# A change to a kernel

A Trainium2 kernel in raw Bass. Each change is traced through the code before it is run; then its result is given, and at the end why.

## The inputs

The reference program's inputs, by name, type and shape:

~~~text
x: float32 [2, 1024, 256]
cond_1024: float32 [2, 256]
L0_cond_w_q: float32 [256, 256]
L0_cond_b_q: float32 [256]
L0_cond_w_k: float32 [256, 256]
L0_cond_b_k: float32 [256]
L0_cond_w_v: float32 [256, 256]
L0_cond_b_v: float32 [256]
L0_cond_w_o: float32 [256, 256]
L0_cond_b_o: float32 [256]
L0_cond_w_f1: float32 [256, 1024]
L0_cond_b_f1: float32 [1024]
L0_cond_w_f2: float32 [1024, 256]
L0_cond_b_f2: float32 [256]
L0_cond_w_ada: float32 [256, 1536]
L0_cond_b_ada: float32 [1536]
~~~

## The kernel

This version passes the check below. Parts that the changes do not touch are left out, as marked.

~~~python
import math
from contextlib import ExitStack
import numpy as np
import concourse.bass as bass
from concourse import mybir
F32 = mybir.dt.float32
F16 = mybir.dt.float16
I32 = mybir.dt.int32
ALU = mybir.AluOpType
ACT = mybir.ActivationFunctionType
AX_X = mybir.AxisListType.X
P = 128
B, S, D, H, FF = 2, 1024, 256, 16, 1024
HD = D // H
KD = D // P
KF = FF // P
TILES = B * S // P
TB = TILES // B
CH = 2
HG = 4
RING = 3
QW = 512
GROUPS = B * (S // QW) * (H // HG)
KT = S // P
KTU = 2
UNITS = GROUPS * KT * KTU
SUMS_LAG = 2
UT = QW // P
LAYER_UNITS = TILES // UT
LAST_ROWS = UT * (LAYER_UNITS - 1)
EPS = 1e-7
EPS2 = EPS * EPS
MAX_TANH = float(np.float32(1.0 - 1e-5))
A = math.atanh(MAX_TANH)
def _beta(a, b):
    return math.exp(math.lgamma(a) + math.lgamma(b) - math.lgamma(a + b))
C = _beta(HD / 2, 0.5) / _beta(D / 2, 0.5)
assert C * C > H and A * A / math.sqrt(HD) < 60
SH1, SC1, G1, SH2, SC2, G2 = range(6)
def _atanh_series():
    w = (0.5 - 0.5 * np.cos(np.pi * (np.arange(2000) + 0.5) / 2000)) * 9 / 49
    fit = np.polynomial.chebyshev.Chebyshev.fit(w, np.arctanh(np.sqrt(w)) / np.sqrt(w), 4)
    return [float(c) for c in fit.convert(kind=np.polynomial.Polynomial).coef]
ATANH = _atanh_series()
def group(g):
    n = H // HG
    return g // (2 * n), g // n % 2, g % n
def key_tile_order():
    first = [(g, kt) for part in (range(0, 4), range(4, 6), range(6, KT)) for g in range(2) for kt in part]
    return first + [(g, kt) for g in range(2, GROUPS) for kt in range(KT)]
ORDER = key_tile_order()
LAST = [ORDER.index((g, KT - 1)) for g in range(GROUPS)]
def timeline():
    fill = {}
    def put(unit, *jobs):
        for job in jobs:
            fill.setdefault(int(unit), []).append(job)
# ... lines 58 to 67 left out
        for kind, later in PROJ_STEPS:
# ... lines 69 to 71 left out
    def layers(v, n, d):
        for kind, each, later in LAYER_STEPS:
            for i, m in enumerate(later):
                put(n + m * d, (kind, each * v + i))
# ... lines 76 to 95 left out
EARLY = (
    (0, ("parts", 3)), (13, ("qkT", 6)), (13, ("qkT", 7)),
    (2, ("x_stats", 1)), (9, ("x_norm", 1)), (22, ("x_rstd", 1)))
PROJ_AT = (22, 46, 76, 100)
PROJ_STEPS = (
    ("u", 0), ("u_sq", 2), ("uT", 2), ("za", 5), ("zv", 5), ("zb", 7), ("split", 7), ("parts", 12))
QKT_STEPS = (21, 23)
LAYERS_AT = (72, 138, 201)
LAYERS_PACE = (1.0, 1.0, 0.9)
LAYER_STEPS = (
# ... lines 106 to 108 left out
    ("ffF", 2, (41, 43)), ("end", 1, (39,)), ("end_y", 1, (43,)), ("end_sq", 4, (49, 50, 51, 52)),
    ("end_norm", 1, (52,)), ("end_tanh", 1, (56,)))
ACC_STEPS = (6, 9)
ON_POOL = 1
TIMELINE = timeline()
SCORES, SUMS = 2, 6
BANKS = {
    "ada": lambda n: {0: SUMS, 5: SUMS + 1}.get(n, SCORES + n - 1),
    "foldT": lambda n: SUMS + n % 2, "foldF": lambda n: SUMS + n, "foldP": lambda n: SUMS, "foldB": lambda n: SUMS,
    "uT": lambda n: 0, "za": lambda n: 1, "zv": lambda n: 0, "zb": lambda n: SUMS + 1 if n < 4 else 1,
    "qT": lambda n: SCORES + 2 * (n % 2) if n < 6 else 0, "kT": lambda n: SCORES + 1 + 2 * (n % 2) if n < 6 else 1,
    "accT": lambda n: n % 2, "oT": lambda n: n % 2, "y": lambda n: n % 2, "u2T": lambda n: n % 2,
    "ffG": lambda n: n % 2, "ffF": lambda n: n % 2,
}
EARLY_TILES = {"u_first": range(0, CH), "u_rest": range(CH, TB)}
TOKEN_STEPS = ("x_rstd", "u_first", "u_rest", "u_sq", "x1_rstd", "mid", "mid_tanh", "u2_norm", "end", "end_norm",
               "end_tanh")
def uses_of_banks():
    at, count = {}, [0] * 8
    for kind, n in TIMELINE:
        for key in ("kT", "qT") if kind == "qkT" else (kind,):
            if key in BANKS:
                bank = BANKS[key](n)
                at[key, n] = (bank, count[bank])
                count[bank] += 1
    return at, count
BANK_USE, BANK_USES = uses_of_banks()
def build(nc, x, cond_t, w_ada, b_ada, w_qkv, b_qkv, w_o, b_o, w_f1, b_f1, b_f1_cols, w_f2, b_f2, out):
    with ExitStack() as ctx:
        def sb(name, shape, dt=F32):
            return ctx.enter_context(nc.sbuf_tensor(name, shape, dt))
        def sem(name):
            return ctx.enter_context(nc.semaphore(name))
        x_sb = sb("x_sb", [P, TILES, D])
        qT = sb("qT", [P, B, H // 2, S], F16)
        kT = sb("kT", [P, B, H // 2, S], F16)
        v1 = sb("v1", [P, TILES, H, HD + 1])
        probs = sb("probs", [P, RING, HG, QW])
        attn0 = sb("attn0", [P, TB, D])
        accT = sb("accT", [P, QW])
        wo_sb = sb("wo_sb", [P, KD, D])
        fg = sb("fg", [P, KD, 2 * D])
        fg_row = sb("fg_row", [P, 2 * D])
        wqkv_sb = sb("wqkv_sb", [P, KD, 3 * D])
        bqkv_sb = sb("bqkv_sb", [P, 3 * D])
        bo_sb = sb("bo_sb", [P, D])
        b2_sb = sb("b2_sb", [P, D])
        mods = sb("mods", [P, B, 6, D])
        identf = sb("identf", [P, P])
        ident = sb("ident", [P, P], F16)
        proj = sb("proj", [P, 4608])
        lay = sb("lay", [P, 2, UT, D])
        small = sb("small", [P, 698])
        u_two = proj[:, 0:512].rearrange("p (t d) -> p t d", t=CH)
        uT = proj[:, 512:1024].rearrange("p (t k m) -> p t k m", t=CH, k=KD)
        z = proj[:, 1024:2560].rearrange("p (t n) -> p t n", t=CH)
        sq = proj[:, 2560:4096].rearrange("p (t n) -> p t n", t=CH)
        q_parts = proj[:, 2560:3584].bitcast(F16).rearrange("p (h s e) -> p h s e", s=4, e=HD)
        k_parts = proj[:, 3584:4608].bitcast(F16).rearrange("p (h s e) -> p h s e", s=4, e=HD)
        q_used = qT[:].bitcast(F32)[:, 0, :, 0:D]
        sq_early = lay[:].rearrange("p i t d -> p (i t d)")[:, 0:CH * 3 * D].rearrange("p (t n) -> p t n", t=CH)
        sqs = [sq_early if c < TB // CH else sq for c in range(TILES // CH)]
        y_sb, x1 = q_used[:, 0:UT], q_used[:, UT:2 * UT]
        u2 = lay[:, 0]
        v_used = v1[:, 0:TB].rearrange("p t h e -> p (t h e)")[:, 0:UT * D]
        tTs = [lay[:, 1].rearrange("p t (k m) -> p t k m", k=KD)] + \
            [v_used.rearrange("p (t k m) -> p t k m", t=UT, k=KD)] * (LAYER_UNITS - 1)
        gz = lay[:, 1]
        pr = probs[:].rearrange("p r h q -> p (r h q)")
        w2w1 = pr[:, 0:4096].rearrange("p (f n) -> p f n", f=KF)
        b1_sb = pr[:, 4096:4096 + FF]
        ada_sb = qT[:, 1].rearrange("p h s -> p (h s)").bitcast(F32)[:, 0:3072].rearrange("p (k n) -> p k n", k=KD)
        k_later = kT[:, 1].rearrange("p h s -> p (h s)").bitcast(F32)
        u_batch = k_later[:, 0:TB * D].rearrange("p (t d) -> p t d", d=D)
        bada_sb = k_later[:, TB * D:TB * D + 6 * D]
        w1_sb = attn0[:].rearrange("p t d -> p (t d)").rearrange("p (k n) -> p k n", k=KD)
        attn1 = kT[:, 0].rearrange("p h s -> p (h s)").bitcast(F32)[:, 0:TB * D].rearrange("p (t d) -> p t d", d=D)
        attn = [attn0[:], attn1]
        dump = mods[:, 0, SH1:SC1 + 1]
        def u_of(c):
            return u_batch[:, CH * c:CH * (c + 1)] if CH * c < TB else u_two
        at = [0]
        def cols(n):
            at[0] += n
            return small[:, at[0] - n:at[0]]
# ... lines 194 to 212 left out
        wk_ps = ctx.enter_context(nc.psum_tensor("wk_ps", [P, 2, 512], F32))
        sc_ps = ctx.enter_context(nc.psum_tensor("sc_ps", [P, 2, 2, QW], F32))
        acc_ps = ctx.enter_context(nc.psum_tensor("acc_ps", [P, 2, QW], F32))
# ... lines 216 to 220 left out
        ld_qkv, ld_bqkv, ld_o, ld_bo = sem("ld_qkv"), sem("ld_bqkv"), sem("ld_o"), sem("ld_bo")
        ld_f1, ld_f2, ld_b1, ld_b1c, ld_b2 = sem("ld_f1"), sem("ld_f2"), sem("ld_b1"), sem("ld_b1c"), sem("ld_b2")
        consts = sem("consts")
        bank_full = [sem(f"bank{i}_full") for i in range(8)]
        bank_free = [sem(f"bank{i}_free") for i in range(8)]
        u_ready = sem("u_ready")
        usq_ready = sem("usq_ready")
        zsq_ready = sem("zsq_ready")
        parts_ready = sem("parts_ready")
        values_ready = sem("values_ready")
        sums_zeroed = sem("sums_zeroed")
        scores_ready = sem("scores_ready")
        probs_ready = sem("probs_ready")
        sums_done = sem("sums_done")
        acc_ready = sem("acc_ready")
        gy_ready = sem("gy_ready")
        y_ready = sem("y_ready")
        ysq_ready = sem("ysq_ready")
        u2_ready, u2sq_ready = sem("u2_ready"), sem("u2sq_ready")
# ... lines 240 to 253 left out
        r1_ready = sem("r1_ready")
        dve_chain, pool_chain, act_chain = sem("dve_chain"), sem("pool_chain"), sem("act_chain")
        block = ctx.enter_context(nc.Block())
        def full(eng, key, n):
            bank, use = BANK_USE[key, n]
            eng.wait_ge(bank_full[bank], use + 1)
            return banks[bank], bank_free[bank]
        def drained(eng, key, n):
            bank, use = BANK_USE[key, n]
            eng.wait_ge(bank_free[bank], use + 1)
        def on_pool(kind, n):
            if kind in ("x_rstd", "u_first", "u_rest", "u_sq"):
                return (kind, n) != ("x_rstd", 0)
            return kind in TOKEN_STEPS and n < ON_POOL
        def token_step(work, kind, n):
            eng, mark, link, ts, mul, add = work.eng, work.mark, work.link, work.ts, work.mul, work.add
            def mobius_norm():
                link(ts(s12, s12, EPS2, ALU.max))
                work.rsqrt(rs12, s12, ts12)
                mark(ts(r_, r_, A, ALU.mult, 1.0, ALU.min))
                link(mul(n_, s2, r_s2))
                mul(tanh_in, n_, r_).then_inc(norm_ready, 1)
            def mobius_factors(x2, tanhs):
                mark(ts(b_, x2, -1.0, ALU.mult, 1.0, ALU.add))
                mark(ts(p_, s3, 2.0, ALU.mult))
                eng.wait_ge(tanh_ready, tanhs)
                link(mul(al, tanh_out, r_s2))
                mark(mul(y2, al, al))
# ... lines 282 to 289 left out
            if kind in ("x_rstd", "x1_rstd"):
                eng.wait_ge(logs_ready, n + 1 if kind == "x_rstd" else B + n + 1)
                st, rstd = ((stats[:, TB * n:TB * (n + 1)], x_rstd[:, TB * n:TB * (n + 1)]) if kind == "x_rstd"
                            else (st1, rstd1))
# ... lines 294 to 302 left out
            elif kind in ("u_first", "u_rest"):
                tiles = slice(EARLY_TILES[kind].start, EARLY_TILES[kind].stop)
                eng.wait_ge(usq_ready, tiles.stop)
                work.clip(ru[:, tiles], usq[:, tiles], clip_t[:, tiles]).then_inc(ru_ready, 1)
            elif kind == "u_sq":
                eng.wait_ge(usq_ready, CH * (n + 1))
                drained(eng, "zb", n - 1)
                work.clip(ru[:, 0:CH], usq[:, 0:CH], clip_t[:, 0:CH]).then_inc(ru_ready, 1)
            elif kind == "mid":
                eng.wait_ge(ysq_ready, UT * (2 * n + 1))
                mobius_norm()
            elif kind == "mid_tanh":
                eng.wait_ge(dots_ready, 3 * n + 1)
                mobius_factors(x_n2[:, UT * n:UT * (n + 1)], 2 * n + 1)
            elif kind == "u2_norm":
                eng.wait_ge(u2sq_ready, UT * (n + 1))
                if n == 0:
                    eng.wait_ge(b1sq_ready, 1)
                link(work.clip(r2, usq2, clip2_t))
                eng.wait_ge(dots_ready, 3 * n + 2)
                mark(mul(d2, d2, r2))
                link(mul(r22, r2, r2))
# ... lines 325 to 331 left out
            elif kind == "end_norm":
                eng.wait_ge(ysq_ready, UT * (2 * n + 2))
                mobius_norm()
            elif kind == "end_tanh":
                eng.wait_ge(dots_ready, 3 * n + 3)
                mobius_factors(n2_1, 2 * n + 2)
        @block.sync
        def _(sp):
            sp.dma_start(x_sb[:, 0:4], x[:, 0:4]).then_inc(ld_x[0], 16)
            sp.dma_start(cond_sb, cond_t).then_inc(ld_cond, 16)
            for i in range(3):
                sp.dma_start(ada_sb[:, :, 512 * i:512 * (i + 1)], w_ada[:, :, 512 * i:512 * (i + 1)]
                             ).then_inc(ld_ada[i], 16)
            sp.dma_start(wqkv_sb[:], w_qkv).then_inc(ld_qkv, 16)
            sp.dma_start(w1_sb, w_f1).then_inc(ld_f1, 16)
            sp.dma_start(w2w1[:, :, 0:D], w_f2).then_inc(ld_f2, 16)
            for i in range(2, 4):
                sp.dma_start(x_sb[:, 4 * i:4 * i + 4], x[:, 4 * i:4 * i + 4]).then_inc(ld_x[i], 16)
            sp.dma_start(wo_sb[:], w_o).then_inc(ld_o, 16)
            for kind, n in TIMELINE:
                if kind == "end_tanh":
                    sp.wait_ge(out_ready, n + 1)
                    sp.dma_start(out[:, UT * n:UT * (n + 1)], u2).then_inc(stored, 16)
            sp.wait_ge(stored, 16 * LAYER_UNITS)
        @block.gpsimd
        def _(pool):
            n = 0
            for t in (identf, ident):
                pool.memset(t[:], 0.0).then_inc(pool_chain, 1)
                n += 1
                pool.wait_ge(pool_chain, n)
                pool.affine_select(out=t[:], in_=t[:], compare_op=ALU.not_equal, fill=1.0, base=0,
                                   pattern=[[-1, P]], channel_multiplier=1).then_inc(consts, 1)
            pool.memset(v1[:, :, :, HD:HD + 1], 1.0).then_inc(consts, 1)
            pool.memset(part_sum, 1.0 / 32).then_inc(consts, 1)
            work = Work(pool, pool_chain, spare=pool_spare)
            work.count = n
            for kind, n in TIMELINE:
                if on_pool(kind, n):
                    token_step(work, kind, n)
                elif kind == "x1_norm":
                    pool.wait_ge(stats_ready, n + 1)
                    if n:
                        pool.wait_ge(stored, 16 * n)
                    less_mean = [work.mark(work.ts(u2[:, t], x1[:, t], st1[:, t, 0:1], ALU.subtract))
                                 for t in range(UT)]
                    for t in range(UT):
                        work.after(less_mean[t])
                        work.mul(u2[:, t], u2[:, t], mods[:, UT * n // TB, SC2]).then_inc(centred_ready, 1)
                elif kind == "parts":
                    pool.wait_ge(heads_ready, n + 1)
                    f = ss[:, 0:CH * 3 * H].rearrange("p (t h) -> p t h", t=CH)
                    values = [work.tt(v1[:, CH * n + t, :, 0:HD],
                                      z[:, t, 2 * D:3 * D].rearrange("p (h e) -> p h e", e=HD),
                                      f[:, t, 2 * H:3 * H].unsqueeze(2).to_broadcast([P, H, HD]), ALU.mult)
                              for t in range(CH)]
                    work.mark(values[0])
                    values[1].then_inc(values_ready, 1)
        @block.scalar
        def _(act):
            act.dma_start(x_sb[:, 4:8], x[:, 4:8]).then_inc(ld_x[1], 16)
            act.dma_start(bada_sb, b_ada.partition_broadcast(P)).then_inc(ld_bada, 16)
            act.dma_start(bqkv_sb[:], b_qkv.partition_broadcast(P)).then_inc(ld_bqkv, 16)
            act.dma_start(b1c_sb, b_f1_cols).then_inc(ld_b1c, 16)
            act.dma_start(b1_sb, b_f1.partition_broadcast(P)).then_inc(ld_b1, 16)
            act.dma_start(bo_sb[:], b_o.partition_broadcast(P)).then_inc(ld_bo, 16)
            act.dma_start(b2_sb[:], b_f2.partition_broadcast(P)).then_inc(ld_b2, 16)
            def square(a, junk, total):
                return act.activation(junk, a, ACT.Square, accum_out=total)
            def copy(o, key, n):
                bank, freed = full(act, key, n)
                if o.dtype == F16:
                    bank = bank.bitcast(F16)
                if len(o.shape) == 3:
                    bank = bank.rearrange("p (h m) -> p h m", m=o.shape[2])
                act.activation(o, bank, ACT.Copy).then_inc(freed, 1)
            tanhs = 0
            for kind, n in TIMELINE:
                if kind in ("u_first", "u_rest"):
                    for t in EARLY_TILES[kind]:
                        act.wait_ge(u_ready, t + 1)
                        square(u_batch[:, t], lay[:, t // UT, t % UT], usq[:, t:t + 1]).then_inc(usq_ready, 1)
                elif kind == "u_sq":
                    act.wait_ge(u_ready, CH * (n + 1))
                    for t in range(CH):
                        square(u_two[:, t], sq[:, 0, D * t:D * (t + 1)], usq[:, t:t + 1]).then_inc(usq_ready, 1)
                elif kind == "uT" and CH * n < TB:
                    copy(uT.rearrange("p t k m -> p (t k m)"), kind, n)
                elif kind == "foldT":
                    copy(w2w1[:, 2 * n:2 * n + 2, D:2 * D], kind, n)
                elif kind == "foldF":
                    copy(fg[:, n], kind, n)
                elif kind == "foldP":
                    copy(b1_parts, kind, n)
                    act.wait_ge(ld_b1, 16)
                    square(b1_sb, b1_sb, b1_n2).then_inc(b1sq_ready, 1)
                elif kind == "foldB":
                    copy(fg_row[:], kind, n)
                elif kind == "split":
                    if n == 0:
                        act.wait_ge(usq_ready, TB)
                    if sqs[n] is sq:
                        full(act, "qT", CH * n - 1)
                    for t in range(CH):
                        drained(act, ("zv", "zb")[t], n)
                        act.activation(sqs[n][:, t], z[:, t], ACT.Square).then_inc(zsq_ready, 1)
                elif kind == "qkT" and n < TB:
                    copy(kT[:, 0, :, P * n:P * (n + 1)], "kT", n)
                    copy(qT[:, 0, :, P * n:P * (n + 1)], "qT", n)
                elif kind == "exp":
                    kt = n // KTU
                    act.wait_ge(scores_ready, n + 1)
                    if n % KTU == 0 and kt >= RING:
                        act.wait_ge(sums_done, kt - RING + 1)
                    act.activation(probs[:, kt % RING, 2 * (n % 2):2 * (n % 2) + 2], sc_ps[:, n % 2],
                                   ACT.Exp, scale=1.0 / math.sqrt(HD)).then_inc(probs_ready, 1)
                elif kind == "mid_sq" and n == LAST_ROWS:
                    v = n // UT
                    for t in range(UT):
                        drained(act, "y", 2 * v + t // 2)
                        square(y_sb[:, t], gz[:, t], s1[:, t:t + 1])
                    act.wait_ge(gy_ready, 2 * v + 1)
# ... lines 454 to 456 left out
                elif kind == "acc":
                    act.wait_ge(sums_done, LAST[n] + 1)
                    if n:
                        full(act, "accT", n - 1)
                    act.activation(accT[:], acc_ps[:, n % 2], ACT.Copy).then_inc(acc_ready, 1)
                elif kind == "x1" and n == LAYER_UNITS - 1:
# ... lines 463 to 483 left out
        def _(pe):
            def take(key, n):
                bank, use = BANK_USE[key, n]
                if use:
                    pe.wait_ge(bank_free[bank], use)
                return banks[bank], bank_full[bank]
            def product(o, lhs, rhs):
                for k in range(KD):
                    mm = pe.matmul(o, lhs(k), rhs(k), start=(k == 0), stop=(k == KD - 1))
                return mm
            def turn(bank, tiles):
                i = 0
                for tile in tiles:
                    for k in range(KD):
                        mm = pe.transpose(bank[:, P * i:P * (i + 1)], tile[:, P * k:P * (k + 1)], identf[:])
                        i += 1
                return mm
            for kind, n in TIMELINE:
                if kind == "ada":
# ... lines 503 to 507 left out
                    product(bank, lambda k: cond_sb[:, k, n // 3:n // 3 + 1].to_broadcast([P, P]),
                            lambda k: ada_sb[:, k, 512 * (n % 3):512 * (n % 3 + 1)]).then_inc(filled, 1)
                elif kind == "foldT":
                    if n == 0:
                        pe.wait_ge(ld_f1, 16)
                    bank, filled = take(kind, n)
                    for f in range(2 * n, 2 * n + 2):
                        for k in range(KD):
                            i = 2 * (f % 2) + k
                            mm = pe.transpose(bank[:, P * i:P * (i + 1)], w1_sb[:, k, P * f:P * (f + 1)], identf[:])
                    mm.then_inc(filled, 1)
                elif kind == "foldF":
                    bank, filled = take(kind, n)
# ... lines 521 to 526 left out
                    if n:
                        drained(pe, "foldF", 0)
                        mm = pe.transpose(bank[:, D:D + P], fg[:, 0, D + P:2 * D], identf[:])
                    mm.then_inc(filled, 1)
                elif kind == "foldP":
                    bank, filled = take(kind, n)
                    pe.wait_ge(ld_b1c, 16)
                    for f in range(KF):
                        j = f % 4
                        mm = pe.matmul(bank[32 * j:32 * (j + 1)], b1c_sb[:, f:f + 1].to_broadcast([P, 32]), w2w1[:, f],
                                       start=(f < 4), stop=(f >= 4), tile_position=(0, 32 * j))
                    mm.then_inc(filled, 1)
                elif kind == "foldB":
                    drained(pe, "foldP", n)
                    bank, filled = take(kind, n)
                    pe.matmul(bank, part_sum.to_broadcast([P, P]), b1_parts, start=True, stop=True
                              ).then_inc(filled, 1)
                elif kind == "uT":
                    bank, filled = take(kind, n)
                    pe.wait_ge(u_ready, CH * (n + 1))
                    if n == 0:
                        pe.wait_ge(consts, 4)
                    turn(bank, [u_of(n)[:, t] for t in range(CH)]).then_inc(filled, 1)
                elif kind == "za":
                    if n == 0:
                        pe.wait_ge(ld_qkv, 16)
                    drained(pe, "uT", n)
                    bank, filled = take("za", n)
                    product(bank, lambda k: uT[:, 0, k], lambda k: wqkv_sb[:, k, 0:2 * D]).then_inc(filled, 1)
                elif kind == "zv":
                    bank, filled = take("zv", n)
                    for t in range(CH):
                        mm = product(bank[:, D * t:D * (t + 1)], lambda k: uT[:, t, k],
                                     lambda k: wqkv_sb[:, k, 2 * D:3 * D])
                    mm.then_inc(filled, 1)
                elif kind == "zb":
                    bank, filled = take("zb", n)
                    product(bank, lambda k: uT[:, 1, k], lambda k: wqkv_sb[:, k, 0:2 * D]).then_inc(filled, 1)
                elif kind == "qkT":
                    pe.wait_ge(parts_ready, n // CH + 1)
                    for parts, key in ((k_parts, "kT"), (q_parts, "qT")):
                        bank, filled = take(key, n)
                        for h in range(H // 2):
                            h0 = H * (n % CH) + 2 * h
                            mm = pe.transpose(bank.bitcast(F16)[:, P * h:P * (h + 1)],
                                              parts[:, h0:h0 + 2].rearrange("p h s e -> p (h s e)"), ident[:])
                        mm.then_inc(filled, 1)
                elif kind == "exp":
                    g, kt = ORDER[n // KTU]
                    b, qh, hg = group(g)
                    if n == 0:
                        for i in range(SCORES, SUMS):
                            pe.wait_ge(bank_free[i], BANK_USES[i])
                    if n % KTU == 0 and hg == 0:
                        if qh == 0:
                            drained(pe, "kT", TB * b + kt)
                        if kt == 0:
                            for t in range(UT):
                                drained(pe, "qT", TB * b + UT * qh + t)
                    if n >= 2:
                        pe.wait_ge(probs_ready, n - 1)
                    for j in range(2):
                        rows = slice(64 * j, 64 * (j + 1))
                        mm = pe.matmul(sc_ps[:, n % 2, j], kT[rows, b, 2 * hg + n % 2, P * kt:P * (kt + 1)],
                                       qT[rows, b, 2 * hg + n % 2, QW * qh:QW * (qh + 1)], start=True, stop=True,
                                       tile_position=(64 * j, 0))
                    mm.then_inc(scores_ready, 1)
                elif kind == "sums":
                    g, kt = ORDER[n]
                    b, _, hg = group(g)
                    pe.wait_ge(probs_ready, KTU * (n + 1))
                    if n == 0:
                        pe.wait_ge(sums_zeroed, 1)
                    if kt == 0 and g >= 2:
                        pe.wait_ge(acc_ready, g - 1)
                    if g in (0, GROUPS // 2) and kt % CH == 0:
                        pe.wait_ge(values_ready, (TB * b + kt) // CH + 1)
                    for j in range(HG):
                        mm = pe.matmul(acc_ps[32 * j:32 * j + HD + 1, g % 2], v1[:, TB * b + kt, HG * hg + j],
                                       probs[:, n % RING, j], start=(kt == 0), stop=(kt == KT - 1),
                                       tile_position=(0, 32 * j))
                    mm.then_inc(sums_done, 1)
                elif kind == "accT":
                    bank, filled = take(kind, n)
                    pe.wait_ge(acc_ready, n + 1)
                    for t in range(UT):
                        mm = pe.transpose(bank[:, P * t:P * (t + 1)], accT[:, P * t:P * (t + 1)], identf[:])
                    mm.then_inc(filled, 1)
                elif kind == "oT":
                    drained(pe, "accT", (H // HG) * (n // 2 + 1) - 1)
                    bank, filled = take(kind, n)
                    turn(bank, [attn[2 * n // TB][:, (2 * n + t) % TB] for t in range(2)]).then_inc(filled, 1)
                elif kind == "y":
                    if n == 0:
# ... lines 621 to 623 left out
                    for t in range(2):
                        mm = product(bank[:, D * t:D * (t + 1)], lambda k: tTs[n // 2][:, 2 * (n % 2) + t, k],
                                     lambda k: wo_sb[:, k])
                    mm.then_inc(filled, 1)
                elif kind == "u2T":
                    pe.wait_ge(u2_ready, n // 2 + 1)
                    bank, filled = take(kind, n)
                    turn(bank, [u2[:, 2 * (n % 2) + t] for t in range(2)]).then_inc(filled, 1)
                elif kind in ("ffG", "ffF"):
                    if n == 0:
# ... lines 634 to 637 left out
                    for t in range(2):
                        mm = product(bank[:, D * t:D * (t + 1)], lambda k: tTs[n // 2][:, 2 * (n % 2) + t, k],
                                     lambda k: fg[:, k, part])
                    mm.then_inc(filled, 1)
        @block.vector
        def _(dve):
            work = Work(dve, dve_chain)
            mark, after, link, tt, ts, stt = work.mark, work.after, work.link, work.tt, work.ts, work.stt
            def square(a, junk, total):
                return dve.tensor_tensor_reduce(junk, a, a, 1.0, 0.0, ALU.mult, ALU.add, total)
            def dots(a, b, o, uses):
                if uses > 1:
                    dve.wait_ge(dots_ready, uses - 1)
                done = []
                for t in range(UT):
                    if t >= 2:
                        after(done[t - 2])
                    ins = dve.tensor_tensor_reduce(dump[:, t % 2], a(t), b(t), 1.0, 0.0, ALU.mult, ALU.add,
                                                   o[:, t:t + 1])
                    if t < UT - 1:
                        done.append(mark(ins))
                ins.then_inc(dots_ready, 1)
# ... lines 660 to 677 left out
            def row_norm(st, n2, w):
                t1, t2, n, s = (t[:, 0:w] for t in rowt[0:4])
                mean, var = st[:, :, 0], st[:, :, 1]
                link(tt(t1, mean, mean, ALU.mult))
                link(tt(t1, t1, var, ALU.add))
                mark(ts(n2, t1, float(D), ALU.mult))
                link(ts(t1, t1, float(D), ALU.mult, EPS2, ALU.max))
                work.rsqrt(t2, t1, n)
                link(tt(n, t1, t2, ALU.mult))
                link(ts(n, n, MAX_TANH, ALU.min))
                atanh(s, n, w).then_inc(logs_ready, 1)
            def row_stats(st, raw, done):
                for t, ready in enumerate(raw):
                    after(ready)
                    ins = dve.bn_aggr(st[:, t], bn[:, t])
                    if t < len(raw) - 1:
                        mark(ins)
                ins.then_inc(done, 1)
            def x_stats(b):
                raw = []
                for t in range(TB):
                    if t % 4 == 0:
                        dve.wait_ge(ld_x[2 * b + t // 4], 16)
                    raw.append(mark(dve.bn_stats(bn[:, t], x_sb[:, TB * b + t])))
                row_stats(stats[:, TB * b:TB * (b + 1)], raw, x_stats_ready)
                dve.wait_ge(x_stats_ready, b + 1)
            def modulate(o, rows, st, rstd, scale, shift, w, done):
                first = []
                for t in range(w + 1):
                    if t < w:
                        first.append(mark(stt(o(t), rows(t), st(t), scale, ALU.subtract, ALU.mult)))
                    if t:
                        after(first[t - 1])
                        stt(o(t - 1), o(t - 1), rstd(t - 1), shift, ALU.mult, ALU.add).then_inc(done, 1)
            def mobius_ab(uses):
                dve.wait_ge(ab_ready, uses)
                link(dve.reciprocal(t_, t_))
                tt(a_, a_, t_, ALU.mult).then_inc(a_ready, 1)
                link(tt(b_, b_, t_, ALU.mult))
# ... lines 717 to 722 left out
            for kind, n in TIMELINE:
                if kind in TOKEN_STEPS and not on_pool(kind, n) and kind != "end_tanh":
                    token_step(work, kind, n)
                if kind == "ada_add":
                    bank, freed = full(dve, "ada", n)
                    tt(mods[:, n // 3, 2 * (n % 3):2 * (n % 3) + 2].rearrange("p m d -> p (m d)"), bank,
                       bada_sb[:, 512 * (n % 3):512 * (n % 3 + 1)], ALU.add).then_inc(freed, 1)
                elif kind == "x_stats":
                    x_stats(n)
# ... lines 732 to 744 left out
                elif kind == "uT" and CH * n >= TB:
                    bank, freed = full(dve, kind, n)
                    dve.tensor_copy(uT.rearrange("p t k m -> p (t k m)"), bank).then_inc(freed, 1)
                elif kind in ("za", "zv", "zb"):
                    if n == 0:
# ... lines 750 to 752 left out
                    if kind == "za":
                        if n:
                            dve.wait_ge(values_ready, n)
                        dve.wait_ge(ru_ready, 1 if n == 0 else max(2, n - TB // CH + 3))
                        stt(z[:, 0, 0:2 * D], bank, ru[:, t0:t0 + 1], bqkv_sb[:, 0:2 * D],
                            ALU.mult, ALU.add).then_inc(freed, 1)
                    elif kind == "zv":
                        mark(stt(z[:, 0, 2 * D:], bank[:, 0:D], ru[:, t0:t0 + 1], bqkv_sb[:, 2 * D:],
                                 ALU.mult, ALU.add))
                        stt(z[:, 1, 2 * D:], bank[:, D:2 * D], ru[:, t0 + 1:t0 + 2], bqkv_sb[:, 2 * D:],
                            ALU.mult, ALU.add).then_inc(freed, 1)
                    else:
                        stt(z[:, 1, 0:2 * D], bank, ru[:, t0 + 1:t0 + 2], bqkv_sb[:, 0:2 * D],
                            ALU.mult, ALU.add).then_inc(freed, 1)
                elif kind == "split":
                    if n:
                        dve.wait_ge(values_ready, n)
                    nh = CH * 3 * H
                    for t in range(CH):
                        dve.wait_ge(zsq_ready, CH * n + t + 1)
                        link(dve.tensor_reduce(ss[:, 3 * H * t:3 * H * (t + 1)],
                                               sqs[n][:, t].rearrange("p (h e) -> p h e", e=HD), AX_X, ALU.add))
                    link(dve.tensor_reduce(ss[:, nh:], ss[:, 0:nh].rearrange("p (s h) -> p s h", h=H), AX_X, ALU.add))
                    link(ts(ss, ss, EPS2, ALU.max))
                    work.rsqrt(rn, ss, split_t)
                    link(ts(rn[:, nh:], rn[:, nh:], C * A, ALU.mult, C, ALU.min))
                    stt(ss[:, 0:nh].rearrange("p (s h) -> p s h", h=H),
                        rn[:, 0:nh].rearrange("p (s h) -> p s h", h=H), A,
                        rn[:, nh:].unsqueeze(2).to_broadcast([P, CH * 3, H]), ALU.mult, ALU.min
                        ).then_inc(heads_ready, 1)
                elif kind == "parts":
                    dve.wait_ge(heads_ready, n + 1)
                    if n:
                        full(dve, "qT", CH * n - 1)
                    f = ss[:, 0:CH * 3 * H].rearrange("p (t h) -> p t h", t=CH)
                    qk = [mark(tt(z[:, t, 0:2 * D].rearrange("p (h e) -> p h e", e=HD),
                                  z[:, t, 0:2 * D].rearrange("p (h e) -> p h e", e=HD),
                                  f[:, t, 0:2 * H].unsqueeze(2).to_broadcast([P, 2 * H, HD]), ALU.mult))
                          for t in range(CH)]
                    his = []
                    for t in range(CH):
                        after(qk[t])
                        for s, parts in ((0, q_parts), (1, k_parts)):
                            his.append(mark(dve.tensor_copy(
                                parts[:, H * t:H * (t + 1), 0],
                                z[:, t, D * s:D * (s + 1)].rearrange("p (h e) -> p h e", e=HD))))
                    los = []
                    for t in range(CH):
                        for s, parts, lo in ((0, q_parts, 2), (1, k_parts, 1)):
                            after(his[2 * t + s])
                            los.append(mark(tt(parts[:, H * t:H * (t + 1), lo],
                                               z[:, t, D * s:D * (s + 1)].rearrange("p (h e) -> p h e", e=HD),
                                               parts[:, H * t:H * (t + 1), 0], ALU.subtract)))
                    mark(dve.tensor_copy(q_parts[:, :, 1], q_parts[:, :, 0]))
                    after(los[-1])
                    mark(dve.tensor_copy(q_parts[:, :, 3], q_parts[:, :, 2]))
                    dve.tensor_copy(k_parts[:, :, 2:4], k_parts[:, :, 0:2]).then_inc(parts_ready, 1)
                elif kind == "qkT" and n >= TB:
                    for key, dst in (("kT", kT), ("qT", qT)):
                        bank, freed = full(dve, key, n)
                        dve.tensor_copy(dst[:, 1, :, P * (n - TB):P * (n - TB + 1)],
                                        bank.bitcast(F16).rearrange("p (h m) -> p h m", m=P)).then_inc(freed, 1)
                elif kind == "sums_zero":
                    for i in range(SUMS, 8):
                        dve.wait_ge(bank_free[i], BANK_USES[i])
                    dve.memset(acc_ps[:], 0.0).then_inc(sums_zeroed, 1)
                elif kind == "accT":
                    b, qh, hg = group(n)
                    bank, freed = full(dve, kind, n)
                    rows = bank.rearrange("p (t h e) -> p t h e", h=HG, e=32)
                    if n:
                        drained(dve, "accT", n - 1)
                    link(dve.reciprocal(rden, rows[:, :, :, HD]))
                    o = attn[b][:, UT * qh:UT * (qh + 1), HG * HD * hg:HG * HD * (hg + 1)]
                    tt(o.rearrange("p t (h e) -> p t h e", e=HD), rows[:, :, :, 0:HD],
                       rden.unsqueeze(3).to_broadcast([P, UT, HG, HD]), ALU.mult).then_inc(freed, 1)
                elif kind in ("oT", "u2T"):
                    bank, freed = full(dve, kind, n)
                    dve.tensor_copy(tTs[n // 2][:, 2 * (n % 2):2 * (n % 2) + 2].rearrange("p t k m -> p (t k m)"), bank
                                    ).then_inc(freed, 1)
                elif kind == "y":
                    if n == 0:
# ... lines 835 to 838 left out
                    mark(stt(y_sb[:, 2 * (n % 2)], bank[:, 0:D], 1.0 / C, bo_sb[:], ALU.mult, ALU.add))
                    stt(y_sb[:, 2 * (n % 2) + 1], bank[:, D:], 1.0 / C, bo_sb[:], ALU.mult, ALU.add).then_inc(freed, 1)
                elif kind == "gy":
                    drained(dve, "y", 2 * n + 1)
# ... lines 843 to 846 left out
                elif kind in ("mid_sq", "end_sq") and n < LAST_ROWS:
                    t, squares = n % UT, 2 * UT * (n // UT) + n % UT + (UT if kind == "end_sq" else 0)
                    if t == 0:
                        dve.wait_ge(dots_ready, 3 * (n // UT) + (3 if kind == "end_sq" else 1))
                    else:
                        dve.wait_ge(ysq_ready, squares)
                        after(first_square)
                    first_square = mark(square(y_sb[:, t], dump[:, 0], s1[:, t:t + 1]))
                    square((gz if kind == "end_sq" else x1)[:, t], dump[:, 1], s2[:, t:t + 1]).then_inc(ysq_ready, 1)
                elif kind == "u2_sq" and n < LAST_ROWS:
                    t = n % UT
# ... lines 858 to 892 left out
                elif kind == "ffG":
                    bank, freed = full(dve, kind, n)
                    for i in range(2):
# ... lines 896 to 903 left out
                        if i:
                            ins.then_inc(freed, 1)
                            drained(dve, kind, n)
                        else:
                            first_ug = mark(ins)
                elif kind == "ffF" and n // 2 < LAYER_UNITS - 1:
                    bank, freed = full(dve, kind, n)
                    dve.wait_ge(u2sq_ready, UT * (n // 2 + 1))
                    dve.tensor_copy(y_sb[:, 2 * (n % 2):2 * (n % 2) + 2], bank.rearrange("p (t d) -> p t d", t=2)
                                    ).then_inc(freed, 1)
                elif kind == "end_y":
                    b = UT * n // TB
# ... lines 916 to 953 left out
class Work:
    def __init__(self, eng, chain, spare=None):
        self.eng, self.chain, self.spare, self.count = eng, chain, spare, 0
    def mark(self, ins):
        self.count += 1
        ins.then_inc(self.chain, 1)
        return self.count
    def after(self, n):
        self.eng.wait_ge(self.chain, n)
    def link(self, ins):
        self.after(self.mark(ins))
    def tt(self, o, a, b, op):
        return self.eng.tensor_tensor(o, a, b, op)
    def ts(self, o, a, s1, op1, s2=None, op2=None):
        if op2 is None:
            return self.eng.tensor_scalar(o, a, s1, None, op1)
        return self.eng.tensor_scalar(o, a, s1, s2, op1, op2)
    def stt(self, o, a, s, b, op1, op2):
        return self.eng.scalar_tensor_tensor(o, a, s, b, op1, op2)
    def mul(self, o, a, b):
        return self.tt(o, a, b, ALU.mult)
    def add(self, o, a, b):
        return self.tt(o, a, b, ALU.add)
# ... lines 977 to 1000 left out
    def clip(self, r, n2, t):
        self.link(self.ts(n2, n2, EPS2, ALU.max))
        self.rsqrt(r, n2, t)
        return self.ts(r, r, A, ALU.mult, 1.0, ALU.min)
def kernel(x, cond_1024, L0_cond_w_q, L0_cond_b_q, L0_cond_w_k, L0_cond_b_k, L0_cond_w_v, L0_cond_b_v,
# ... lines 1006 to 1009 left out
    def rows(w):
        w = np.asarray(w)
        return np.ascontiguousarray(w.reshape(-1, P, w.shape[-1]).transpose(1, 0, 2))
# ... lines 1013 to 1026 left out
    ap = {k: nc.dram_tensor(k, a.shape, mybir.dt.from_np(a.dtype), kind="ExternalInput").ap()
          for k, a in arrays.items()}
    out = nc.dram_tensor("out_x", (P, TILES, D), F32, kind="ExternalOutput").ap()
# ... lines 1030 to 1035 left out
~~~

## The check

Each version is built for the chip and then run in the instruction-level simulator with its race detector on. The run must end, and the outputs must be finite and agree with the reference within bounds. A version can fail by a data race, a semaphore race, a deadlock, NaN or inf, wrong values, a read of memory that it has not written, or a refusal by the build. The simulator fills memory that was never written with NaN and refuses most reads of bytes that still belong to an earlier tile.

## Change 1, to the kernel above

~~~diff
--- before.py
+++ after.py
@@ -116,7 +116,6 @@
     "ada": lambda n: {0: SUMS, 5: SUMS + 1}.get(n, SCORES + n - 1),
     "foldT": lambda n: SUMS + n % 2, "foldF": lambda n: SUMS + n, "foldP": lambda n: SUMS, "foldB": lambda n: SUMS,
     "uT": lambda n: 0, "za": lambda n: 1, "zv": lambda n: 0, "zb": lambda n: SUMS + 1 if n < 4 else 1,
-    "qT": lambda n: SCORES + 2 * (n % 2) if n < 6 else 0, "kT": lambda n: SCORES + 1 + 2 * (n % 2) if n < 6 else 1,
     "accT": lambda n: n % 2, "oT": lambda n: n % 2, "y": lambda n: n % 2, "u2T": lambda n: n % 2,
     "ffG": lambda n: n % 2, "ffF": lambda n: n % 2,
 }
@@ -126,11 +125,10 @@
 def uses_of_banks():
     at, count = {}, [0] * 8
     for kind, n in TIMELINE:
-        for key in ("kT", "qT") if kind == "qkT" else (kind,):
-            if key in BANKS:
-                bank = BANKS[key](n)
-                at[key, n] = (bank, count[bank])
-                count[bank] += 1
+        if kind in BANKS:
+            bank = BANKS[kind](n)
+            at[kind, n] = (bank, count[bank])
+            count[bank] += 1
     return at, count
 BANK_USE, BANK_USES = uses_of_banks()
 def build(nc, x, cond_t, w_ada, b_ada, w_qkv, b_qkv, w_o, b_o, w_f1, b_f1, b_f1_cols, w_f2, b_f2, out):
@@ -155,16 +153,16 @@
         b2_sb = sb("b2_sb", [P, D])
         mods = sb("mods", [P, B, 6, D])
         identf = sb("identf", [P, P])
-        ident = sb("ident", [P, P], F16)
-        proj = sb("proj", [P, 4608])
+        proj = sb("proj", [P, 4096])
+        parts = sb("parts", [P, 2, CH, 4 * D], F16)
         lay = sb("lay", [P, 2, UT, D])
         small = sb("small", [P, 698])
         u_two = proj[:, 0:512].rearrange("p (t d) -> p t d", t=CH)
         uT = proj[:, 512:1024].rearrange("p (t k m) -> p t k m", t=CH, k=KD)
         z = proj[:, 1024:2560].rearrange("p (t n) -> p t n", t=CH)
         sq = proj[:, 2560:4096].rearrange("p (t n) -> p t n", t=CH)
-        q_parts = proj[:, 2560:3584].bitcast(F16).rearrange("p (h s e) -> p h s e", s=4, e=HD)
-        k_parts = proj[:, 3584:4608].bitcast(F16).rearrange("p (h s e) -> p h s e", s=4, e=HD)
+        q_rows, k_rows = parts[:, 0], parts[:, 1]
+        q_parts, k_parts = (parts[:, i].rearrange("p t (h s e) -> p (t h) s e", s=4, e=HD) for i in range(2))
         q_used = qT[:].bitcast(F32)[:, 0, :, 0:D]
         sq_early = lay[:].rearrange("p i t d -> p (i t d)")[:, 0:CH * 3 * D].rearrange("p (t n) -> p t n", t=CH)
         sqs = [sq_early if c < TB // CH else sq for c in range(TILES // CH)]
@@ -227,6 +225,8 @@
         usq_ready = sem("usq_ready")
         zsq_ready = sem("zsq_ready")
         parts_ready = sem("parts_ready")
+        kT_ready = [sem(f"kT{t}_ready") for t in range(TILES)]
+        qT_ready = [sem(f"qT{t}_ready") for t in range(TILES)]
         values_ready = sem("values_ready")
         sums_zeroed = sem("sums_zeroed")
         scores_ready = sem("scores_ready")
@@ -261,6 +261,10 @@
         def drained(eng, key, n):
             bank, use = BANK_USE[key, n]
             eng.wait_ge(bank_free[bank], use + 1)
+        def turned(eng, n):
+            for t in range(CH * n, CH * (n + 1)):
+                eng.wait_ge(kT_ready[t], 16)
+                eng.wait_ge(qT_ready[t], 16)
         def on_pool(kind, n):
             if kind in ("x_rstd", "u_first", "u_rest", "u_sq"):
                 return (kind, n) != ("x_rstd", 0)
@@ -349,19 +353,23 @@
                 sp.dma_start(x_sb[:, 4 * i:4 * i + 4], x[:, 4 * i:4 * i + 4]).then_inc(ld_x[i], 16)
             sp.dma_start(wo_sb[:], w_o).then_inc(ld_o, 16)
             for kind, n in TIMELINE:
-                if kind == "end_tanh":
+                if kind == "qkT":
+                    sp.wait_ge(parts_ready, n // CH + 1)
+                    b, cols_ = n // TB, slice(P * (n % TB), P * (n % TB + 1))
+                    sp.dma_start_transpose(kT[:, b, :, cols_], k_rows[:, n % CH]).then_inc(kT_ready[n], 16)
+                    sp.dma_start_transpose(qT[:, b, :, cols_], q_rows[:, n % CH]).then_inc(qT_ready[n], 16)
+                elif kind == "end_tanh":
                     sp.wait_ge(out_ready, n + 1)
                     sp.dma_start(out[:, UT * n:UT * (n + 1)], u2).then_inc(stored, 16)
             sp.wait_ge(stored, 16 * LAYER_UNITS)
         @block.gpsimd
         def _(pool):
             n = 0
-            for t in (identf, ident):
-                pool.memset(t[:], 0.0).then_inc(pool_chain, 1)
-                n += 1
-                pool.wait_ge(pool_chain, n)
-                pool.affine_select(out=t[:], in_=t[:], compare_op=ALU.not_equal, fill=1.0, base=0,
-                                   pattern=[[-1, P]], channel_multiplier=1).then_inc(consts, 1)
+            pool.memset(identf[:], 0.0).then_inc(pool_chain, 1)
+            n += 1
+            pool.wait_ge(pool_chain, n)
+            pool.affine_select(out=identf[:], in_=identf[:], compare_op=ALU.not_equal, fill=1.0, base=0,
+                               pattern=[[-1, P]], channel_multiplier=1).then_inc(consts, 1)
             pool.memset(v1[:, :, :, HD:HD + 1], 1.0).then_inc(consts, 1)
             pool.memset(part_sum, 1.0 / 32).then_inc(consts, 1)
             work = Work(pool, pool_chain, spare=pool_spare)
@@ -400,8 +408,6 @@
                 return act.activation(junk, a, ACT.Square, accum_out=total)
             def copy(o, key, n):
                 bank, freed = full(act, key, n)
-                if o.dtype == F16:
-                    bank = bank.bitcast(F16)
                 if len(o.shape) == 3:
                     bank = bank.rearrange("p (h m) -> p h m", m=o.shape[2])
                 act.activation(o, bank, ACT.Copy).then_inc(freed, 1)
@@ -430,14 +436,9 @@
                 elif kind == "split":
                     if n == 0:
                         act.wait_ge(usq_ready, TB)
-                    if sqs[n] is sq:
-                        full(act, "qT", CH * n - 1)
                     for t in range(CH):
                         drained(act, ("zv", "zb")[t], n)
                         act.activation(sqs[n][:, t], z[:, t], ACT.Square).then_inc(zsq_ready, 1)
-                elif kind == "qkT" and n < TB:
-                    copy(kT[:, 0, :, P * n:P * (n + 1)], "kT", n)
-                    copy(qT[:, 0, :, P * n:P * (n + 1)], "qT", n)
                 elif kind == "exp":
                     kt = n // KTU
                     act.wait_ge(scores_ready, n + 1)
@@ -545,7 +546,7 @@
                     bank, filled = take(kind, n)
                     pe.wait_ge(u_ready, CH * (n + 1))
                     if n == 0:
-                        pe.wait_ge(consts, 4)
+                        pe.wait_ge(consts, 3)
                     turn(bank, [u_of(n)[:, t] for t in range(CH)]).then_inc(filled, 1)
                 elif kind == "za":
                     if n == 0:
@@ -562,15 +563,6 @@
                 elif kind == "zb":
                     bank, filled = take("zb", n)
                     product(bank, lambda k: uT[:, 1, k], lambda k: wqkv_sb[:, k, 0:2 * D]).then_inc(filled, 1)
-                elif kind == "qkT":
-                    pe.wait_ge(parts_ready, n // CH + 1)
-                    for parts, key in ((k_parts, "kT"), (q_parts, "qT")):
-                        bank, filled = take(key, n)
-                        for h in range(H // 2):
-                            h0 = H * (n % CH) + 2 * h
-                            mm = pe.transpose(bank.bitcast(F16)[:, P * h:P * (h + 1)],
-                                              parts[:, h0:h0 + 2].rearrange("p h s e -> p (h s e)"), ident[:])
-                        mm.then_inc(filled, 1)
                 elif kind == "exp":
                     g, kt = ORDER[n // KTU]
                     b, qh, hg = group(g)
@@ -579,10 +571,10 @@
                             pe.wait_ge(bank_free[i], BANK_USES[i])
                     if n % KTU == 0 and hg == 0:
                         if qh == 0:
-                            drained(pe, "kT", TB * b + kt)
+                            pe.wait_ge(kT_ready[TB * b + kt], 16)
                         if kt == 0:
                             for t in range(UT):
-                                drained(pe, "qT", TB * b + UT * qh + t)
+                                pe.wait_ge(qT_ready[TB * b + UT * qh + t], 16)
                     if n >= 2:
                         pe.wait_ge(probs_ready, n - 1)
                     for j in range(2):
@@ -783,7 +775,7 @@
                 elif kind == "parts":
                     dve.wait_ge(heads_ready, n + 1)
                     if n:
-                        full(dve, "qT", CH * n - 1)
+                        turned(dve, n - 1)
                     f = ss[:, 0:CH * 3 * H].rearrange("p (t h) -> p t h", t=CH)
                     qk = [mark(tt(z[:, t, 0:2 * D].rearrange("p (h e) -> p h e", e=HD),
                                   z[:, t, 0:2 * D].rearrange("p (h e) -> p h e", e=HD),
@@ -807,11 +799,6 @@
                     after(los[-1])
                     mark(dve.tensor_copy(q_parts[:, :, 3], q_parts[:, :, 2]))
                     dve.tensor_copy(k_parts[:, :, 2:4], k_parts[:, :, 0:2]).then_inc(parts_ready, 1)
-                elif kind == "qkT" and n >= TB:
-                    for key, dst in (("kT", kT), ("qT", qT)):
-                        bank, freed = full(dve, key, n)
-                        dve.tensor_copy(dst[:, 1, :, P * (n - TB):P * (n - TB + 1)],
-                                        bank.bitcast(F16).rearrange("p (h m) -> p h m", m=P)).then_inc(freed, 1)
                 elif kind == "sums_zero":
                     for i in range(SUMS, 8):
                         dve.wait_ge(bank_free[i], BANK_USES[i])
~~~

### Trace

1. The hunks, in the diff's order.
   - `BANKS` loses "qT" and "kT"; `uses_of_banks` counts by `kind` only.
   - `ident` goes and `proj` shrinks to 4096 columns. A new F16 `parts` of [128, 2, 2, 1024] holds `q_rows`, `k_rows` and the views `q_parts`, `k_parts`.
   - There are 32 new semaphores, `kT_ready[t]` and `qT_ready[t]`, and a helper `turned`.
   - Sync issues two `dma_start_transpose` per "qkT".
   - Pool builds one identity, and the PE waits `consts` 3 instead of 4.
   - ACT loses its F16 bitcast, its "qT" wait in "split" and its copies for n < 8. PE loses its transposes. DVE loses its copies for n >= 8.
   - "exp" on PE waits on the new semaphores, and "parts" on DVE calls `turned(dve, n - 1)`.

2. Does SBUF still hold everything? `parts` takes 2·2·1024·2 = 8192 B; `proj` gives back 2048 and `ident` 256, a net growth of 5888 B. Per partition: x_sb 16384, qT and kT 65536, v1 17408, probs 24576, attn0 8192, accT 2048, wo 2048, fg 4096, fg_row 2048, wqkv 6144, bqkv 3072, bo and b2 2048, mods 12288, identf 512, proj 16384, parts 8192, lay 8192, small 2792. The sum is 201960 B, against about 208 KiB = 212992 B usable. It fits. The printed and added semaphores stay below the 256 on the core, of which some are reserved, as far as they are visible.

3. Is the transpose legal and does it land correctly? The source `k_rows[:, n % CH]` is [128, 1024] F16 and the destination `kT[:, b, :, cols_]` is [128, 8, 128] F16. The Trainium skill's DMA page allows the transpose from SP, with 2-byte data, a partition dimension that is a multiple of 16 and an SBUF destination aligned to 32 bytes. Here there are 128 partitions, column offsets step 256 B and row blocks 2048 B. Column c of the source is h·64 + s·16 + e. Block j of 128 columns is heads 2j and 2j+1, exactly what the old `parts[:, h0:h0 + 2]` transposed into `P * h`. So out[p, j, m] = in[m, 128j + p] gives the old layout. The Trainium skill does not say how the builder's call treats a three-dimensional output; that remains a residual risk.

4. Could two transposes corrupt each other? The DMA page warns about different descriptor streams in flight together. Every transpose here is issued from `sp`; ACT and Pool issue none. One stream only.

5. Who writes `parts` before sync reads it? The DVE writes q sections 0, 2, 1, 3 and k sections 0, 1, then 2:4 with `.then_inc(parts_ready, 1)`. All four sections of both tiles are covered. The final copy waits `after(los[-1])`, and VectorE is a strict FIFO whose last instruction carries the increment. For n = 0 and 1 sync waits 1, for 6 and 7 it waits 4, for 15 it waits 8. Counts match parts 0 to 7.

6. May DVE overwrite `parts` while a DMA reads it? For parts 1, `turned(dve, 0)` waits tiles 0 and 1, both kT and qT, at 16. For parts 7 it waits tiles 12 and 13. Each semaphore serves one DMA, so 16 means that DMA has landed; no other transfer can fill the count. This closes the write-after-read as well as a semaphore race.

7. Could sync block that chain? Sync runs "qkT" and "end_tanh" in TIMELINE order. "qkT" 6 and 7 are placed at unit 13, before parts 4 at 22 + 12 = 34. The last "qkT" falls at 100 + 23 = 123, and the first layer's "end_tanh" at about 72 + 56 = 128. `timeline` is partly left out, but these offsets show no store ahead of a transpose that it needs. The initial loads, `x_sb` included, are all issued earlier. No cycle appears.

8. For n >= 8 the DMA overwrites aliases: kT[:, 1] is `u_batch` and `bada_sb`, qT[:, 1] is `ada_sb`. Formerly PE order helped here. Now the only gate is `parts_ready` >= 5. `sums_zero` waits all uses of banks 6 and 7 (ada 0 and 5), and PE's first "exp" waits all uses of banks 2 to 5 (ada 1 to 4). PE's "sums" 0 waits `sums_zeroed`. PE's "za" 4, at unit 27, follows both in PE order; its bank feeds DVE's z, then parts 4. Thus every read of `ada_sb` by PE and of `bada_sb` by DVE precedes.

9. `u_batch` is read by PE in "uT" 0 to 3 and by ACT in `square`. "uT" 3 fills a bank that is copied before "za" 3, which precedes parts 3 and then parts 4. The ACT squares reach DVE by `usq_ready` and `ru_ready`. Closed as well.

10. ACT dropped `full(act, "qT", CH * n - 1)`. Is `sq` still safe? It stays at proj 2560:4096, now apart from `parts`. Its other reader is DVE's `tensor_reduce` in "split". ACT's "u_sq" n writes `sq` after `u_ready` CH·(n+1), which DVE raises for the later tiles after its split n-1; "split" n also waits the drained z banks, which DVE frees after those reads. `sq_early` is in `lay`, untouched.

11. PE "exp": tile kt of a batch waits `kT_ready[TB * b + kt]` when hg and qh are 0, and four `qT_ready` at kt = 0. For qh = 1 the K tiles were awaited in the earlier group, in PE order. For the first pair ORDER runs g = 0 before g = 1 in each part, so g = 1 rests on waits already met. The batch 1 groups wait tiles 8 to 15. No operand is read early.

12. `consts` now gets three increments: the identity, the ones of v1 and `part_sum`. The printed wait is 3. `pool_chain` is 1 and `work.count = n` is 1, so Pool's later links agree. A `consts` wait in an omitted PE line cannot be judged.

13. PSUM counts: banks 2 to 5 keep one use each, from ada 1 to 4, and `BANK_USES` is recomputed, so "exp" waits 1. Banks 0 and 1 lose the uses of n >= 6 on both producer and consumer sides. No printed line still asks for "qT" or "kT" as a key. ACT's remaining copies are fp32, so the bitcast is not missed.

14. Later reuse: `attn1` over kT[:, 0] and `y_sb`, `x1` over qT[:, 0] are written by DVE long after `turned` has awaited tiles 0 to 7. Readers of the old data on PE are ordered by lines this diff does not alter, some left out.

15. Weighing: no certain fault found. The riskiest access is the transpose into kT[:, 1] and qT[:, 1] over the early aliases, closed by `sp.wait_ge(parts_ready, n // CH + 1)` with the chain of step 8; next is the refill of `parts`, closed by `turned(dve, n - 1)`. The residual doubt is the call's acceptance of this shape. A pass is the forecast.

Verdict before the run: it passes the check (chance of passing: 77 in 100).

### Result

The version passed the check. It also gave the right result on a Trainium2 chip.

## Why change 1 passed

A near version failed with a data race:

~~~text
RaceCondition: Single-core race (core 0)
WRITE(proj) without proper synchronization with prior op READ(proj) that updates qT6_ready to 16, but this WRITE only waited on qT6_ready >= 0. The prior op is SDMA packets on HWDGE queue of SP (qSPDynamicHW) engines 0,1,2,3,4,5,6,7,8,9,10,11,12,13,14,15 (#24 on engine 0).
Prior Instruction I-83 :  SP DmaTransposeAnt out=[dt.float16@qT_set+768:[[16384, 128], [1024, 8], [1, 128]]] in=[dt.float16@proj_set+5120:[[9216, 128], [1, 1024]]] tile_src_rows=16 tile_src_cols=128  update:S[qT6_ready]+=16
[cut]
~~~

From that version to this one:

~~~diff
--- before.py
+++ after.py
@@ -154,5 +154,6 @@
         mods = sb("mods", [P, B, 6, D])
         identf = sb("identf", [P, P])
-        proj = sb("proj", [P, 4608])
+        proj = sb("proj", [P, 4096])
+        parts = sb("parts", [P, 2, CH, 4 * D], F16)
         lay = sb("lay", [P, 2, UT, D])
         small = sb("small", [P, 698])
@@ -161,8 +162,6 @@
         z = proj[:, 1024:2560].rearrange("p (t n) -> p t n", t=CH)
         sq = proj[:, 2560:4096].rearrange("p (t n) -> p t n", t=CH)
-        q_rows = proj[:, 2560:3584].bitcast(F16).rearrange("p (t n) -> p t n", t=CH)
-        k_rows = proj[:, 3584:4608].bitcast(F16).rearrange("p (t n) -> p t n", t=CH)
-        q_parts = proj[:, 2560:3584].bitcast(F16).rearrange("p (h s e) -> p h s e", s=4, e=HD)
-        k_parts = proj[:, 3584:4608].bitcast(F16).rearrange("p (h s e) -> p h s e", s=4, e=HD)
+        q_rows, k_rows = parts[:, 0], parts[:, 1]
+        q_parts, k_parts = (parts[:, i].rearrange("p t (h s e) -> p (t h) s e", s=4, e=HD) for i in range(2))
         q_used = qT[:].bitcast(F32)[:, 0, :, 0:D]
         sq_early = lay[:].rearrange("p i t d -> p (i t d)")[:, 0:CH * 3 * D].rearrange("p (t n) -> p t n", t=CH)
@@ -438,6 +437,4 @@
                     if n == 0:
                         act.wait_ge(usq_ready, TB)
-                    if sqs[n] is sq:
-                        turned(act, n - 1)
                     for t in range(CH):
                         drained(act, ("zv", "zb")[t], n)
~~~

The easiest place to break is the transpose's source. A `dma_start_transpose` on SP reads its rows until `qT_ready[n]` reaches 16, and no engine's program order covers that read. Here `parts = sb("parts", [P, 2, CH, 4 * D], F16)` gives the rows their own buffer. Its only writer, DVE's "parts", first runs `turned(dve, n - 1)` for every n above 0.

In the near version the q rows were `proj[:, 2560:3584]`, inside `sq = proj[:, 2560:4096]`. The message's input starts at F16 element 5120, which is fp32 column 2560; output offset 768 is tile 6. Its write to `proj` had waited only for `qT6_ready >= 0`. The write's instruction is cut. Likely it is ACT's "u_sq" 4: `sq[:, 0, D * t:D * (t + 1)]` for t = 0, 1 covers 2560 to 3071, exactly tile 6's rows. It waits only `u_ready`, while the near version's `turned(act, n - 1)` stood in the later "split".

Before the change, ACT's `copy(qT[:, 0, :, P * n:P * (n + 1)], "qT", n)` waited for the PE transposes of tiles 6 and 7 before ACT reached "u_sq" 4. The change removes that copy. The rule, from the message and the DMA page: the transfer's full semaphore count ends its read. The separate buffer removes the shared bytes, so the ACT wait can go too.

The trace in hindsight. The forecast was right. Step 10 decided it with "now apart from `parts`", joined to step 6's `turned` wait. Step 10 did not say that the removed ACT copies had waited for the transposes of tiles 6 and 7 before "u_sq" 4.

Recounted: the sum of 201960 B, the `parts_ready` values 1, 4 and 8, `consts` 3, and units 27, 34, 123 and 128.

The result settles step 3's doubt about the three-dimensional output; the message too shows that call built, with steps of 1024 and 1 element. Steps 7, 12 and 14, and step 2's semaphore count, rested partly on left-out lines. The chip run gave the right result; no chip run of the near version is shown.

To carry over. When engine transposes become DMA transposes, list every writer of the source's bytes, through every alias, and check that each is ordered after the transfer's completion, as by a wait for its full semaphore count, its own or passed on through another engine's signal, or touches other bytes. A removed copy may have been the wait that ordered a scratch write.
